# A change to a kernel

A Trainium2 kernel in raw Bass. Each change is traced through the code before it is run; then its result is given, and at the end why.

## The inputs

The reference program's inputs, by name, type and shape:

~~~text
x: float32 [16, 64, 256]
ctx_2048: float32 [16, 64, 256]
mask_BxS2_bk0: bool [16, 64]
g_xattn: float32 [2]
g_ffn: float32 [2]
L0_xattn_w: float32 [256]
L0_xattn_u: float32 [256]
L0_ffn_w_gate_up: float32 [2048, 256]
L0_ffn_w_proj: float32 [256, 1024]
L1_ffn_weight: float32 [256, 256]
L1_ffn_weight_scale: float32 []
L1_ffn_bias: float32 [256]
~~~

## The kernel

This version passes the check below. Parts that the changes do not touch are left out, as marked.

~~~python
from contextlib import ExitStack
import concourse.bass as bass
from concourse import mybir
from concourse.alu_op_type import AluOpType as ALU
ACT = mybir.ActivationFunctionType
AX_X = mybir.AxisListType.X
F32 = mybir.dt.float32
BF16 = mybir.dt.bfloat16
FP16 = mybir.dt.float16
U16 = mybir.dt.uint16
U8 = mybir.dt.uint8
P = 128
LN_EPS = 1e-5
RMS_EPS = 2.0 ** -23
GROUP = 64
SCALE_MIN = 1e-8
# ... lines 17 to 20 left out
FP8_LEAST_NORMAL = 2.0 ** -6
FP8_MAGIC = 1.5 * 2.0 ** 20
MASKED = 1e30
def gated_blocks(nc, x, ctx_in, mask, g_xattn, g_ffn, w_decay, u_bonus, w_gate_up, w_proj,
                 w_lin, w_lin_scale, b_lin, out):
    B, T, C = x.shape
    H = w_proj.shape[1]
    NTOK = B * T
    TILES = NTOK // P
    CHUNKS = 2
    TPC = TILES // CHUNKS
    CT = TPC * P
    BPC = B // CHUNKS
    CH = C // P
    HT = H // P
    RG = 4
    PAIRS = 6
    PARTS = [(0, TPC, 2), (TPC, TPC // 2, 4), (TPC + TPC // 2, TPC // 2, 6)]
    GU_PAIRS = 4
    assert (C, T, H, CT) == (256, 64, 1024, 512)
    with ExitStack() as ctx:
        def sb(name, shape, dt=F32):
            return ctx.enter_context(nc.sbuf_tensor(name, shape, dt))
        def sem(name):
            return ctx.enter_context(nc.semaphore(name))
        ps = ctx.enter_context(nc.psum_tensor("ps", [P, 8, 512], F32))
# ... lines 47 to 55 left out
        wscale = sb("wscale", [P, PAIRS, 1024], BF16)
        wmask = sb("wmask", [P, 2, 1024], BF16)
        wsign = sb("wsign", [P, 2, 1024], BF16)
        ident = sb("ident", [P, P])
# ... lines 60 to 76 left out
        tg = sb("tg", [P, 4])
# ... lines 78 to 80 left out
        GV = sb("GV", [P, CHUNKS * CH, BPC, T])
        SV = sb("SV", [P, CHUNKS * CH, CT])
        S1 = sb("S1", [P, CHUNKS * CH, CT])
# ... lines 84 to 97 left out
        hbuf = sb("hbuf", [P, 2, CT])
        sq = sb("sq", [P, 2, CT])
        sqsum = sb("sqsum", [P, CHUNKS, CT])
# ... lines 101 to 116 left out
        wls = sb("wls", [P, 1])
        wl = sb("wl", [P, CH, C])
        wl_parts = sb("wl_parts", [P, 3, CH, C], BF16)
        amax = sb("amax", [P, len(PARTS)])
        amax1 = sb("amax1", [P, 1])
        amax_all = sb("amax_all", [P, 1])
        fscale = sb("fscale", [P, 1])
        finv = sb("finv", [P, 1])
        hhi = wgu_raw.rearrange("p g r c -> p (g r c)").bitcast(FP16).rearrange("p (h j t) -> p h j t", h=CHUNKS, j=HT)
        hlo = GR.rearrange("p g k b t -> p (g k b t)").bitcast(FP16).rearrange("p (h j t) -> p h j t", h=CHUNKS, j=HT)
# ... lines 127 to 135 stand in the diff
        xq = wabs[:, 0:2, :]
        res = xs
        in_x = [sem("in_x0"), sem("in_x1")]
# ... lines 139 to 172 left out
        res_ready = [sem(f"res_ready{i}") for i in range(4)]
# ... lines 174 to 182 left out
        wsum_ps = sem("wsum_ps")
        wsc_raw = sem("wsc_raw")
        wsc_ready = sem("wsc_ready")
# ... lines 186 to 194 left out
        xnT_ps = sem("xnT_ps")
# ... lines 196 to 202 left out
        sq_ready = sem("sq_ready")
        hlo_ready = sem("hlo_ready")
        sqsum_ready = sem("sqsum_ready")
# ... lines 206 to 209 left out
        qT_ps = sem("qT_ps")
# ... lines 211 to 219 left out
        xn3T_ready = sem("xn3T_ready")
        amax_ready = sem("amax_ready")
        amax_done = sem("amax_done")
        wlT_ps = sem("wlT_ps")
# ... lines 224 to 232 stand in the diff
        out_t = out.rearrange("b t c -> (b t) c").rearrange("(i p) c -> p i c", p=P)
        wgu_t = w_gate_up.rearrange("(g r p) c -> g p r c", g=RG, p=P)
        wp_t = w_proj.rearrange("(d p) h -> p d h", p=P)
        wlin_t = w_lin.rearrange("(o p) i -> p o i", p=P)
# ... lines 237 to 242 stand in the diff
            for h in range(CHUNKS):
                sp.dma_start(xs[:, h * TPC:(h + 1) * TPC, :], x_t[:, h * TPC:(h + 1) * TPC, :]).then_inc(in_x[h], 16)
                if h == 0:
                    sp.dma_start(w_row[:, :], w_decay.rearrange("(a c) -> a c", a=1)).then_inc(in_cols, 16)
                    with nc.allow_non_contiguous_dma(reason="256 channel values onto the partitions"):
                        sp.dma_start(wcol[:, :], w_decay.rearrange("(c p) -> p c", p=P)).then_inc(in_cols, 16)
                        sp.dma_start(ucol[:, :], u_bonus.rearrange("(c p) -> p c", p=P)).then_inc(in_cols, 16)
                sp.dma_start(ctx_sb[:, h * TPC:(h + 1) * TPC, :], ctx_t[:, h * TPC:(h + 1) * TPC, :]).then_inc(in_ctx[h], 16)
                g = ROW_GROUPS[h]
                sp.dma_start(wgu_raw[:, g, :, :], wgu_t[g]).then_inc(in_wgu[g], 16)
            for g in ROW_GROUPS[2:]:
                sp.dma_start(wgu_raw[:, g, :, :], wgu_t[g]).then_inc(in_wgu[g], 16)
            sp.dma_start(wp_raw[:, :, :], wp_t).then_inc(in_wp, 16)
            sp.dma_start(wlin_raw[:, :, :], wlin_t).then_inc(in_wlin, 16)
            sp.dma_start(bias_bc[:, :], b_lin.partition_broadcast(P)).then_inc(in_bias, 16)
            for s in range(2):
# ... lines 259 to 264 stand in the diff
        def _(pool):
            own = [0]
            def link(ins):
# ... lines 268 to 270 left out
            pool.memset(ident[:, :], 0.0).then_inc(ident_0, 1)
# ... lines 272 to 284 left out
            def power(stage, first, n, count):
                tiles = slice(first, first + n)
                pool.wait_ge(mv_ready[stage], count)
                link(pool.tensor_scalar(ve[:, stage, tiles], mv[:, stage, tiles, 1], LN_EPS, 1.0, ALU.add, ALU.mult))
                pool.tensor_tensor(rstd[:, stage, tiles], ve[:, stage, tiles], minus_half[:, 0:n],
                                   ALU.pow).then_inc(rstd_ready[stage], 1)
            def quant_there_0(p):
                b = p % 2
                pool.wait_ge(wsc_ready, p + 1)
                pool.wait_ge(wsum_ps, p + 1)
                if p >= 2:
                    pool.wait_ge(wq_ready, p - 1)
                pool.tensor_tensor(wmask[:, b, :], wscale[:, p, :], wabs[:, p, :], ALU.subtract).then_inc(wdiff_ready, 1)
            def quant_there_1(p):
# ... lines 299 to 301 left out
                pool.tensor_tensor(wmask[:, b, :], wmask[:, b, :], wsign[:, b, :], ALU.mult).then_inc(wmag_ready[1], 1)
            def wkv_products(k):
# ... lines 304 to 307 left out
                pool.tensor_tensor(GV[:, k, :, 1:T], Gs[:, k, :, 1:T], v[:, :, 0:T - 1], ALU.mult).then_inc(GV_ready, 1)
            def wkv_out(k):
                pool.wait_ge(Rv_ready, k + 1)
                pool.tensor_tensor(num[:, k, :, :], num[:, k, :, :], SV[:, k, :].rearrange("p (b t) -> p b t", t=T),
                                   ALU.add).then_inc(num_ready, 1)
                pool.wait_ge(num_ready, k + 1)
                pool.wait_ge(inv_ready, k + 1)
                pool.tensor_tensor(y[:, k, :], num[:, k, :, :].rearrange("p b t -> p (b t)"), den[:, k, :],
                                   ALU.mult).then_inc(y_ready, 1)
# ... lines 317 to 319 left out
            for c in range(CH):
                pool.tensor_scalar(dec[:, c, :], dec[:, c, :], decay[:, c:c + 1], 0.0, ALU.mult,
                                   ALU.add).then_inc(dec_ready, 1)
            power(0, TPC, TPC, 2)
            wkv_products(0)
            wkv_products(1)
# ... lines 326 to 333 stand in the diff
            pool.partition_all_reduce(gmax_all[:, :], gmax[:, :], P, bass.bass_isa.ReduceOp.max).then_inc(gmax_done, 1)
            quant_there_0(3)
            quant_there_1(3)
            pool.wait_ge(in_mask, 32)
            link(pool.tensor_scalar(mask_f[:, :, :], mask_u8[:, :, :], 1.0, 0.0, ALU.mult, ALU.add))
            pool.memset(E[:, :, :], 0.0)
            pool.tensor_scalar(mask_add[:, :, :], mask_f[:, :, :], -1.0, MASKED, ALU.add, ALU.mult).then_inc(const_ready, 1)
# ... lines 341 to 343 left out
            def weight_part(n):
                if n == 0:
                    pool.wait_ge(wl_f, 1)
                    ins = pool.tensor_scalar(wl_parts[:, 0, :, :], wl[:, :, :], 1.0, 0.0, ALU.mult, ALU.add)
                elif n == 1:
                    ins = pool.tensor_tensor(wl_res[:, 0, :, :], wl[:, :, :], wl_parts[:, 0, :, :], ALU.subtract)
                elif n == 2:
                    ins = pool.tensor_scalar(wl_parts[:, 1, :, :], wl_res[:, 0, :, :], 1.0, 0.0, ALU.mult, ALU.add)
                else:
                    ins = pool.tensor_tensor(wl_parts[:, 2, :, :], wl_res[:, 0, :, :], wl_parts[:, 1, :, :], ALU.subtract)
                ins.then_inc(wl_ready, 1)
            def sum_squares(h):
# ... lines 356 to 378 stand in the diff
                pool.tensor_tensor(rinv[:, h, :], msq[:, h, :], minus_half[:, :], ALU.pow).then_inc(rinv_ready, 1)
            def add_bias(q):
                first, n, _ = PARTS[q]
                pool.wait_ge(xn_ready[3], q + 1)
                for i in range(first, first + n):
                    ins = pool.tensor_tensor(res[:, i, :], res[:, i, :], bias_g[:, :], ALU.add)
                ins.then_inc(resb_ready, 1)
            def part_power(stage, q):
                power(stage, PARTS[q][0], PARTS[q][1], q + 1)
            sum_squares(0)
            sum_squares(1)
            rms_power(1)
            part_power(2, 1)
            part_power(2, 2)
# ... lines 393 to 403 stand in the diff
            act.dma_start(gates[:, 2:4], g_ffn.partition_broadcast(P)).then_inc(in_gates, 16)
            act.dma_start(wls[:, :], w_lin_scale.partition_broadcast(P)).then_inc(in_wls, 16)
            act.wait_ge(in_gates, 32)
            act.activation(tg[:, :], gates[:, :], ACT.Tanh).then_inc(tg_ready, 1)
# ... lines 408 to 410 left out
            def front_values(h):
                for c in range(CH):
                    act.wait_ge(vT_ready, CH * h + c + 1)
                    act.activation(ctxT[:, c, h * CT:(h + 1) * CT], ps[:, 2 + c, :], ACT.Copy).then_inc(ctxT_ready, 1)
# ... lines 415 to 423 left out
            def invert(k):
                act.wait_ge(den_ready, k + 1)
                act.activation(den[:, k, :], den[:, k, :], ACT.Ln).then_inc(ln_den, 1)
                act.wait_ge(ln_den, k + 1)
                act.activation(den[:, k, :], den[:, k, :], ACT.Exp, scale=-1.0).then_inc(inv_ready, 1)
            def weights_in(p):
                act.wait_ge(wT_ps, p + 1)
                act.activation(wT[:, p, :], ps[:, 4:6, :].rearrange("p a b -> p (a b)"), ACT.Copy).then_inc(wT_ready, 1)
            def scales_in(p):
                act.wait_ge(wsum_ps, p + 1)
                act.activation(wscale[:, p, :], ps[:, 6:8, :].rearrange("p a b -> p (a b)"), ACT.Copy,
                               scale=1.0 / GROUP).then_inc(wsc_raw, 1)
            def xn_high(h):
                for c in range(CH):
                    act.wait_ge(xnT_ps, CH * h + c + 1)
                    act.activation(xhi[:, h, c, :], ps[:, 2 + c, :], ACT.Copy).then_inc(xhi_ready, 1)
# ... lines 440 to 462 stand in the diff
                b = n % 2
                act.wait_ge(gate_ps, n + 1)
                if n >= 2:
                    act.wait_ge(h_ready, n - 1)
                act.activation(sil[:, b, :], ps[:, 4 + 2 * b, :], ACT.Silu).then_inc(sil_ready, 1)
            def ffn_back(n):
# ... lines 469 to 477 stand in the diff
            def q_in(q):
                cols, n, bank = columns(q)
                for c in range(CH):
                    act.wait_ge(qT_ps, CH * q + c + 1)
                    act.activation(qT[:, c, cols], ps[:, bank + c, 0:n], ACT.Copy).then_inc(qT_ready, 1)
            for n in range(CHUNKS * HT):
# ... lines 484 to 492 stand in the diff
            def softmax_exp(q):
                first, n, _ = PARTS[q]
                act.wait_ge(scs_ready, q + 1)
# ... lines 496 to 499 left out
            def attn_in(q):
                cols, n, bank = columns(q)
                act.wait_ge(ET_ps, q + 1)
                act.activation(ET[:, cols], ps[:, bank + 1, 0:n], ACT.Copy).then_inc(ET_ready, 1)
            def xn3_in(q):
                cols, n, bank = columns(q)
                for c in range(CH):
                    act.wait_ge(xn3T_ps, CH * q + c + 1)
                    act.activation(xn3T[:, c, cols], ps[:, bank + c, 0:n], ACT.Copy).then_inc(xn3T_ready, 1)
# ... lines 509 to 513 left out
            softmax_exp(2)
            xn3_in(0)
            attn_in(1)
# ... lines 517 to 522 stand in the diff
                pe.wait_ge(in_ctx[h], 16)
                for c in range(CH):
                    if h > 0:
                        pe.wait_ge(ctxT_ready, CH * (h - 1) + c + 1)
                    for i in range(TPC):
                        t = pe.transpose(ps[:, 2 + c, i * P:(i + 1) * P],
                                         ctx_sb[:, h * TPC + i, c * P:(c + 1) * P], ident[:, :])
# ... lines 530 to 545 left out
            def weight_transposes(p):
# ... lines 547 to 553 left out
                for a in range(2):
                    for i in range(4):
                        if p < GU_PAIRS:
                            src = wgu_raw[:, g, i, a * P:(a + 1) * P]
                        else:
                            ht = 4 * (p - GU_PAIRS) + 2 * a + i // 2
                            src = wp_raw[:, i % 2, ht * P:(ht + 1) * P]
                        t = pe.transpose(ps[:, 4 + a, i * P:(i + 1) * P], src, ident[:, :])
# ... lines 562 to 569 stand in the diff
                mm.then_inc(wsum_ps, 1)
            def scale_picks():
                pe.wait_ge(wsc_ready, GU_PAIRS)
                pe.wait_ge(wT_ready, PAIRS)
                for p in range(GU_PAIRS):
                    for q in range(8):
                        n = 2 * (8 * (2 * (p % 2) + p // 2) + q)
                        mm = pe.matmul(ps[:, 5, n:n + 2], wscale[:, p, q * P:(q + 1) * P], group_pick[:, :],
                                       start=True, stop=True)
                mm.then_inc(gmax_ps, 1)
            def y_back(h):
                bank = 2 * h
                pe.wait_ge(y_ready, CH * (h + 1))
                if h == 0:
                    pe.wait_ge(R_ready, CHUNKS * CH)
                else:
                    pe.wait_ge(wl_f, 1)
                for i in range(TPC):
                    for c in range(CH):
                        o = (i % 2) * C + c * P
                        t = pe.transpose(ps[:, bank + i // 2, o:o + P], y[:, CH * h + c, i * P:(i + 1) * P], ident[:, :])
                    if i % 2:
                        t.then_inc(yT_ready, 1)
            def channel_major(stage, count, first, n, bank, ready):
                pe.wait_ge(xn_ready[stage], count)
                for c in range(CH):
                    for i in range(n):
                        t = pe.transpose(ps[:, bank + c, i * P:(i + 1) * P], xn[:, first + i, c * P:(c + 1) * P],
                                         ident[:, :])
                    t.then_inc(ready, 1)
            def gate_up(n):
# ... lines 601 to 619 left out
            def project(h, j):
                if h == 0 and j == 0:
                    pe.wait_ge(wq_ready, PAIRS)
                if h > 0 and j == 0:
                    pe.wait_ge(res_ready[2], 1)
                pe.wait_ge(hlo_ready, h * HT + j + 1)
                wp = wT[:, GU_PAIRS + j // 4, (j % 4) * C:(j % 4 + 1) * C]
                for i in range(TPC):
                    o = (i % 2) * C
                    for part, first in ((hhi, True), (hlo, False)):
                        mm = pe.matmul(ps[:, i // 2, o:o + C], part[:, h, j, i * P:(i + 1) * P], wp,
                                       start=(first and j == 0 and i % 2 == 0), stop=(not first and j == HT - 1),
                                       skip_group_check=True)
                if j == HT - 1:
                    mm.then_inc(proj_ps, 1)
            def square_sums(h):
                bank = (2, 4)[h]
                pe.wait_ge(sqsum_ready, HT * (h + 1))
# ... lines 638 to 641 left out
            def scores(q):
                first, n, bank = PARTS[q]
                pe.wait_ge(qT_ready, CH * (q + 1))
                for i in range(n):
                    for s in range(2):
                        r = (first + i) * P + 64 * s
                        for c in range(CH):
                            mm = pe.matmul(ps[64 * s:64 * s + 64, bank, i * T:(i + 1) * T],
                                           qT[:, c, r:r + 64], ctxT[:, c, r:r + 64],
                                           start=(c == 0), stop=(c == CH - 1))
                mm.then_inc(sc_ps, 1)
# ... lines 653 to 658 left out
            def attend(q):
                first, n, bank = PARTS[q]
                pe.wait_ge(sc_read, q + 1)
                pe.wait_ge(ET_ready, q + 1)
                for i in range(n):
                    o = (i % 2) * C
                    mm = pe.matmul(ps[:, bank + i // 2, o:o + C], ET[:, (first + i) * P:(first + i + 1) * P],
                                   ctx_sb[:, first + i, :], start=True, stop=True)
                mm.then_inc(att_ps, 1)
            def linear_weight():
                pe.wait_ge(in_wlin, 16)
                for c in range(CH):
                    for o in range(2):
# ... lines 672 to 677 stand in the diff
            front_values(0)
# ... lines 679 to 739 stand in the diff
            channel_major(2, 3, *PARTS[2], qT_ps)
            scores(1)
            scores(2)
            pe.wait_ge(res_ready[3], 1)
            channel_major(3, 1, *PARTS[0], xn3T_ps)
            probs_back(1)
# ... lines 746 to 765 stand in the diff
            own = [0]
            def step(ins):
                own[0] += 1
                ins.then_inc(own_v, 1)
                return own[0]
            def after(count):
                dve.wait_ge(own_v, count)
            flat = "p b t -> p (b t)"
            def ln_stats(stage, first, n):
                last = None
                for i in range(first, first + n):
                    now = step(dve.bn_stats(stats[:, i, :], res[:, i, :]))
                    if i > first:
                        after(last)
                        step(dve.bn_aggr(mv[:, stage, i - 1, :], stats[:, i - 1, :]))
                    last = now
                after(last)
                dve.bn_aggr(mv[:, stage, first + n - 1, :], stats[:, first + n - 1, :]).then_inc(mv_ready[stage], 1)
            def ln_apply(stage, first, n, count):
                dve.wait_ge(mv_ready[stage], count)
                dve.wait_ge(rstd_ready[stage], count)
                for i in range(first, first + n):
                    ins = dve.tensor_scalar(xn[:, i, :], res[:, i, :], mv[:, stage, i, 0:1], rstd[:, stage, i:i + 1],
                                            ALU.subtract, ALU.mult)
                ins.then_inc(xn_ready[stage], 1)
# ... lines 791 to 797 left out
            def wkv_denominator(k, s1):
                after(s1)
                dve.wait_ge(R_ready, k + 1)
                dve.scalar_tensor_tensor(out=den[:, k, :], in0=R[:, k, :, :].rearrange(flat), scalar=WEIGHT_CAP,
                                         in1=S1[:, k, :], op0=ALU.min, op1=ALU.add).then_inc(den_ready, 1)
            def wkv_values(k):
# ... lines 804 to 809 left out
                dve.scalar_tensor_tensor(out=num[:, k, :, :].rearrange(flat), in0=R[:, k, :, :].rearrange(flat),
                                         scalar=WEIGHT_CAP, in1=ctxT[:, c, h * CT:(h + 1) * CT], op0=ALU.min,
                                         op1=ALU.mult).then_inc(Rv_ready, 1)
# ... lines 813 to 815 left out
            def residual(stage, first, n, bank, coef, count):
                for i in range(n):
                    o = (i % 2) * C
                    ins = dve.scalar_tensor_tensor(out=res[:, first + i, :], in0=ps[:, bank + i // 2, o:o + C],
                                                   scalar=coef(first + i), in1=res[:, first + i, :],
                                                   op0=ALU.mult, op1=ALU.add)
                ins.then_inc(res_ready[stage], 1)
                dve.wait_ge(res_ready[stage], count)
            def mix_out(h):
                dve.wait_ge(tg_ready, 1)
                dve.wait_ge(yT_ready, 2 * h + 2)
                residual(1, h * TPC, TPC, 2 * h, lambda i: tg[:, 0:1], h + 1)
            def weights_abs(p):
                dve.wait_ge(wT_ready, p + 1)
# ... lines 830 to 837 stand in the diff
                dve.tensor_scalar(wsign[:, b, :].bitcast(U16), wT[:, p, :].bitcast(U16), 0x8000, None,
                                  ALU.bitwise_and).then_inc(wsign_ready, 1)
                dve.wait_ge(wsign_ready, p + 1)
                dve.tensor_tensor(wT[:, p, :].bitcast(U16), wmask[:, b, :].bitcast(U16), wsign[:, b, :].bitcast(U16),
                                  ALU.bitwise_or).then_inc(wq_ready, 1)
            def quant_mask(p):
                b = p % 2
                dve.wait_ge(wdiff_ready, POOL_PAIRS.index(p) + 1)
                dve.tensor_tensor(wsign[:, b, :], wmask[:, b, :], wabs[:, p, :], ALU.is_lt).then_inc(wmask_ready, 1)
            def quant_here(p):
                b = p % 2
                dve.wait_ge(wsc_ready, p + 1)
                dve.wait_ge(wsum_ps, p + 1)
# ... lines 851 to 856 left out
                dve.tensor_tensor(wmask[:, b, :], wmask[:, b, :], wsign[:, b, :], ALU.mult).then_inc(wmag_ready[0], 1)
            def xn_low(h):
                for c in range(CH):
                    dve.wait_ge(xhi_ready, CH * h + c + 1)
                    dve.tensor_tensor(xlo[:, h, c, :], ps[:, 2 + c, :], xhi[:, h, c, :], ALU.subtract).then_inc(xlo_ready, 1)
            def ffn_mul(n):
# ... lines 863 to 865 left out
                if n >= 2:
                    dve.wait_ge(sq_ready, n - 1)
                    dve.wait_ge(hlo_ready, n - 1)
                dve.scalar_tensor_tensor(out=hbuf[:, b, :], in0=ps[:, 5 + 2 * b, :], scalar=pscale[:, 0:1],
                                         in1=sil[:, b, :], op0=ALU.mult, op1=ALU.mult).then_inc(h_ready, 1)
            def ffn_low(n):
                h, j, b = n // HT, n % HT, n % 2
                dve.wait_ge(hhi_ready, n + 1)
                dve.tensor_tensor(hlo[:, h, j, :], hbuf[:, b, :], hhi[:, h, j, :], ALU.subtract).then_inc(hlo_ready, 1)
            def mean_square(h):
                dve.wait_ge(msq_ps, h + 1)
                dve.tensor_scalar(msq[:, h, :], ps[:, (2, 4)[h], 0:TPC], 1.0 / H, rms_eps[:, 0:1], ALU.mult,
                                  ALU.add).then_inc(msq_ready, 1)
            def ffn_coef(h):
                dve.wait_ge(rinv_ready, h + 1)
                after(step(dve.tensor_scalar(rcoef[:, h, :], rinv[:, h, :], tg[:, 2:3], None, ALU.mult)))
# ... lines 882 to 885 left out
            def softmax_in(q):
# ... lines 887 to 895 left out
                dve.tensor_tensor(scs[:, tiles, :], sc[:, tiles, :], smax[:, tiles].unsqueeze(2).broadcast_to([P, n, T]),
                                  ALU.subtract).then_inc(scs_ready, 1)
            def softmax_out(q):
                tiles = slice(PARTS[q][0], PARTS[q][0] + PARTS[q][1])
                dve.wait_ge(E_ready, 2 * (q + 1))
                after(step(dve.tensor_reduce(ssum[:, tiles], E[:, tiles, :], AX_X, ALU.add)))
                after(step(dve.reciprocal(sinv[:, tiles], ssum[:, tiles])))
                after(step(dve.scalar_tensor_tensor(out=scoef[:, tiles], in0=sinv[:, tiles], scalar=tg[:, 1:2],
                                                    in1=valid[:, tiles], op0=ALU.mult, op1=ALU.mult)))
# ... lines 905 to 928 left out
            def power_of_two():
                dve.wait_ge(gmax_done, 1)
                after(step(dve.tensor_tensor(prod[:, :], gmax_all[:, 0:1], gmax_all[:, 1:2], ALU.mult)))
                after(step(dve.tensor_scalar(pexp[:, :].bitcast(mybir.dt.uint32), prod[:, :].bitcast(mybir.dt.uint32),
                                             0x7F800000, None, ALU.bitwise_and)))
                after(step(dve.reciprocal(prod[:, :], pexp[:, :])))
                after(step(dve.tensor_scalar(pscale[:, :], prod[:, :], 0.25, None, ALU.mult)))
                dve.tensor_scalar(rms_eps[:, :], pscale[:, :], pscale[:, 0:1], RMS_EPS, ALU.mult, ALU.mult)
# ... lines 937 to 944 stand in the diff
            dve.wait_ge(in_cols, 48)
            n1 = step(dve.tensor_scalar(guard[:, :], wcol[:, :], 0.0, None, ALU.max))
            dve.tensor_scalar(decay_in[:, :], wcol[:, :], 0.0, None, ALU.min).then_inc(cols_ready, 1)
            dve.tensor_scalar(ngrow[:, :], w_row[:, :], -1.0, 0.0, ALU.mult, ALU.min).then_inc(guard_rows, 1)
            dve.wait_ge(guard_rows, 1)
            dve.tensor_copy(ngparts[:, 0, :], ngrow[:, :]).then_inc(guard_rows, 1)
            after(n1)
            dve.tensor_tensor(bonus[:, :], ucol[:, :], guard[:, :], ALU.add)
            dve.wait_ge(guard_rows, 2)
            dve.tensor_tensor(ngres[:, :], ngrow[:, :], ngparts[:, 0, :], ALU.subtract).then_inc(guard_rows, 1)
# ... lines 955 to 957 left out
            dve.tensor_tensor(ngparts[:, 2, :], ngres[:, :], ngparts[:, 1, :], ALU.subtract).then_inc(guard_rows, 1)
            dve.wait_ge(in_x[1], 16)
            ln_stats(0, TPC, TPC)
# ... lines 961 to 1034 stand in the diff
            part_stats(2, 2)
            attn_out(0)
            part_apply(2, 1)
# ... lines 1038 to 1046 left out
            softmax_out(2)
# ... lines 1048 to 1050 left out
            greatest(1)
            part_apply(3, 2)
            after(greatest(2))
# ... lines 1054 to 1089 stand in the diff
def kernel(**inputs):
    import numpy as _np
    import concourse.bacc as _bacc
# ... lines 1093 to 1102 left out
    for i, (shape, dtype) in enumerate(_OUTS):
# ... lines 1104 to 1109 left out
~~~

## The check

Each version is built for the chip and then run in the instruction-level simulator with its race detector on. The run must end, and the outputs must be finite and agree with the reference within bounds. A version can fail by a data race, a semaphore race, a deadlock, NaN or inf, wrong values, a read of memory that it has not written, or a refusal by the build. The simulator fills memory that was never written with NaN and refuses most reads of bytes that still belong to an earlier tile.

## Change 1, to the kernel above

~~~diff
--- before.py
+++ after.py
@@ -127,9 +127,10 @@
         qT = S1.rearrange("p (a b) t -> p a (b t)", a=CH)
         ET = wp_raw[:, 0, :]
         wl_res = wp_raw[:, 1, :].rearrange("p (a c o) -> p a c o", a=2, c=CH)
-        xqb, xqe = (wmask[:, n, :].rearrange("p (k t) -> p k t", k=2) for n in range(2))
-        xqm = wsign[:, 0, :].rearrange("p (k t) -> p k t", k=2)
-        xqt = GV[:, 0:2, :, :].rearrange("p k b t -> p k (b t)")
+        xqe = wmask.rearrange("p b (k t) -> p (b k) t", k=2)
+        xqm = wsign.rearrange("p b (k t) -> p (b k) t", k=2)
+        xqt = GV.rearrange("p k b t -> p k (b t)")
+        squares = [sq[:, 0, :], sq[:, 1, :], S1[:, 1, :], S1[:, 3, :]]
         num = GV
         y = SV
         xn3T = den.rearrange("p (a b) t -> p a (b t)", a=CH)
@@ -224,9 +225,13 @@
         wl_f = sem("wl_f")
         wl_ready = sem("wl_ready")
         resb_ready = sem("resb_ready")
-        xq_ready = sem("xq_ready")
+        xq_ready = [sem("xq_ready_dve"), sem("xq_ready_pool")]
         lin_ps = sem("lin_ps")
         fin_ready = sem("fin_ready")
+        last_ready = sem("last_ready")
+        finv_ready = sem("finv_ready")
+        xqb_ready = sem("xqb_ready")
+        xqt_ready = sem("xqt_ready")
         out_done = sem("out_done")
         x_t = x.rearrange("b t c -> (b t) c").rearrange("(i p) c -> p i c", p=P)
         ctx_t = ctx_in.rearrange("b t c -> (b t) c").rearrange("(i p) c -> p i c", p=P)
@@ -237,6 +242,16 @@
         mask_t = mask.rearrange("(i two) m -> two i m", two=2)
         ROW_GROUPS = [0, 2, 1, 3]
         POOL_PAIRS = (1, 3)
+        def act_scales(p):
+            return p + 1 if p == 0 else p
+        def by_half(a):
+            return a.rearrange("p (c t) -> p c t", c=CH)
+        def xqt_block(k):
+            return by_half(xqt[:, k, :])
+        def xqm_block(k):
+            return by_half(xqm[:, k, :])
+        def xq_block(k):
+            return xq[:, :, 2 * k * P:2 * (k + 1) * P]
         block = ctx.enter_context(nc.Block())
         @block.sync
         def _(sp):
@@ -259,6 +274,8 @@
                 sp.dma_start(mask_u8[64 * s:64 * s + 64, :, :], mask_t[s].partition_broadcast(64)).then_inc(in_mask, 16)
             for k in range(4):
                 sp.wait_ge(fin_ready, k + 1)
+                if k == 3:
+                    sp.wait_ge(last_ready, 1)
                 sp.dma_start(out_t[:, 2 * k:2 * k + 2, :], res[:, 2 * k:2 * k + 2, :]).then_inc(out_done, 16)
             sp.wait_ge(out_done, 64)
         @block.gpsimd
@@ -326,8 +343,8 @@
             wkv_out(0)
             wkv_out(1)
             quant_there_0(1)
+            power(1, 0, TPC, 1)
             wkv_products(2)
-            power(1, 0, TPC, 1)
             quant_there_1(1)
             wkv_products(3)
             pool.wait_ge(gmax_ready, 1)
@@ -356,23 +373,23 @@
                 for j in range(HT):
                     pool.wait_ge(sq_ready, h * HT + j + 1)
                     if j == 0:
-                        pool.tensor_scalar(sqsum[:, h, :], sq[:, 0, :], 1.0, 0.0, ALU.mult, ALU.add).then_inc(sqsum_ready, 1)
+                        pool.tensor_scalar(sqsum[:, h, :], squares[0], 1.0, 0.0, ALU.mult, ALU.add).then_inc(sqsum_ready, 1)
                     else:
                         pool.wait_ge(sqsum_ready, h * HT + j)
-                        pool.tensor_tensor(sqsum[:, h, :], sqsum[:, h, :], sq[:, j % 2, :], ALU.add).then_inc(sqsum_ready, 1)
+                        pool.tensor_tensor(sqsum[:, h, :], sqsum[:, h, :], squares[j % 4], ALU.add).then_inc(sqsum_ready, 1)
                     if h == 0 and j == 0:
                         wkv_out(2)
                     if h == 0 and j == 1:
                         wkv_out(3)
-                    if h == 0 and j == 4:
+                    if h == 0 and j == 2:
                         power(1, TPC, TPC, 2)
                     if h == 0 and j >= 4:
                         if j > 4:
                             pool.wait_ge(wl_ready, j - 4)
                         weight_part(j - 4)
-                    if h == 1 and j == 0:
+                    if h == 1 and j == 1:
                         rms_power(0)
-                    if h == 1 and j == 1:
+                    if h == 1 and j == 2:
                         power(2, 0, TPC, 1)
             def rms_power(h):
                 pool.wait_ge(msq_ready, h + 1)
@@ -393,11 +410,13 @@
             part_power(3, 0)
             add_bias(0)
             part_power(3, 1)
+            add_bias(1)
             part_power(3, 2)
             pool.wait_ge(amax_ready, 1)
             pool.partition_all_reduce(amax_all[:, :], amax1[:, :], P, bass.bass_isa.ReduceOp.max).then_inc(amax_done, 1)
-            add_bias(1)
             add_bias(2)
+            pool.wait_ge(xqt_ready, 2)
+            pool.tensor_tensor(xq_block(1), xqt_block(1), xqm_block(1), ALU.subtract).then_inc(xq_ready[1], 1)
         @block.scalar
         def _(act):
             act.dma_start(gates[:, 0:2], g_xattn.partition_broadcast(P)).then_inc(in_gates, 16)
@@ -440,23 +459,22 @@
             front_values(0)
             weights_in(0)
             front_keys(0)
+            weights_in(1)
             scales_in(0)
             invert(0)
-            weights_in(1)
             front_values(1)
             front_keys(1)
+            weights_in(2)
             invert(1)
-            scales_in(1)
-            weights_in(2)
+            weights_in(3)
             scales_in(2)
-            weights_in(3)
+            weights_in(4)
             scales_in(3)
-            weights_in(4)
+            weights_in(5)
             scales_in(4)
-            weights_in(5)
+            invert(2)
             scales_in(5)
             xn_high(0)
-            invert(2)
             invert(3)
             act.preload_act_table_set("silu_and_others")
             def ffn_front(n):
@@ -469,9 +487,9 @@
                 h, j, b = n // HT, n % HT, n % 2
                 act.wait_ge(h_ready, n + 1)
                 act.activation(hhi[:, h, j, :], hbuf[:, b, :], ACT.Copy).then_inc(hhi_ready, 1)
-                if n >= 2:
-                    act.wait_ge(sqsum_ready, n - 1)
-                act.activation(sq[:, b, :], hbuf[:, b, :], ACT.Square).then_inc(sq_ready, 1)
+                if n >= 4:
+                    act.wait_ge(sqsum_ready, n - 3)
+                act.activation(squares[n % 4], hbuf[:, b, :], ACT.Square).then_inc(sq_ready, 1)
             def columns(q):
                 first, n, bank = PARTS[q]
                 return slice(first * P, (first + n) * P), n * P, bank
@@ -484,9 +502,9 @@
                 ffn_front(n)
                 if n >= 1:
                     ffn_back(n - 1)
-                if n == 7:
+                if n == 6:
                     xn_high(1)
-                if n == HT + 4:
+                if n == HT + 5:
                     q_in(0)
             act.preload_act_table_set("natural_log_exp_and_others")
             ffn_back(CHUNKS * HT - 1)
@@ -517,6 +535,16 @@
             attn_in(2)
             xn3_in(1)
             xn3_in(2)
+            act.wait_ge(xn3T_ready, len(PARTS) * CH)
+            act.wait_ge(finv_ready, 1)
+            for k in range(4):
+                act.activation(by_half(xqe[:, k, :]), xn3T[:, :, 2 * k * P:2 * (k + 1) * P], ACT.Copy,
+                               scale=finv[:, 0:1]).then_inc(xqb_ready, 1)
+            for k in range(4):
+                act.wait_ge(lin_ps, k + 1)
+                n = 1 if k == 3 else 2
+                act.activation(res[:, 2 * k:2 * k + n, :].rearrange("p i c -> p (i c)"), ps[:, k, 0:n * C],
+                               ACT.Copy).then_inc(fin_ready, 1)
         @block.tensor
         def _(pe):
             def front_values(h):
@@ -562,8 +590,10 @@
                 t.then_inc(wT_ps, 1)
             def weight_sums(p):
                 pe.wait_ge(wabs_ready, p + 1)
-                if p > 0:
-                    pe.wait_ge(wsc_raw, p)
+                if p == 2:
+                    pe.wait_ge(wsc_ready, 2)
+                elif p > 0:
+                    pe.wait_ge(wsc_raw, act_scales(p - 1))
                 for a in range(2):
                     mm = pe.matmul(ps[:, 6 + a, :], group_ones[:, :], wabs[:, p, a * 512:(a + 1) * 512],
                                    start=True, stop=True)
@@ -672,6 +702,11 @@
                         t = pe.transpose(ps[:, 3, c * C + o * P:c * C + (o + 1) * P],
                                          wlin_raw[:, o, c * P:(c + 1) * P], ident[:, :])
                 t.then_inc(wlT_ps, 1)
+            def residual_back(k, count):
+                pe.wait_ge(resb_ready, count)
+                for i in range(2):
+                    pe.matmul(ps[:, k, i * C:(i + 1) * C], ident[:, :], res[:, 2 * k + i, :],
+                              start=(i == 0), stop=False, skip_group_check=True)
             pe.wait_ge(ident_ready, 1)
             for _ in range(WARM_UP):
                 pe.transpose(ps[:, 7, 0:P], ident[:, :], ident[:, :])
@@ -679,61 +714,62 @@
             weight_transposes(0)
             front_keys(0)
             pe.wait_ge(group_ready, 1)
+            weight_transposes(1)
             weight_sums(0)
-            weight_transposes(1)
             front_values(1)
             front_keys(1)
+            weight_transposes(2)
             weight_sums(1)
-            weight_transposes(2)
+            y_back(0)
+            weight_transposes(3)
             weight_sums(2)
-            weight_transposes(3)
-            y_back(0)
+            weight_transposes(4)
             weight_sums(3)
-            weight_transposes(4)
+            weight_transposes(5)
             weight_sums(4)
-            weight_transposes(5)
             weight_sums(5)
             scale_picks()
             channel_major(1, 1, 0, TPC, 2, xnT_ps)
-            for n in range(6):
+            gate_up(0)
+            linear_weight()
+            for n in range(1, 5):
                 gate_up(n)
-                if n == 2:
-                    linear_weight()
             y_back(1)
+            gate_up(5)
             gate_up(6)
+            pe.wait_ge(res_ready[1], 2)
+            channel_major(1, 2, TPC, TPC, 2, xnT_ps)
             project(0, 0)
             project(0, 1)
             gate_up(7)
             project(0, 2)
             project(0, 3)
             project(0, 4)
+            gate_up(HT)
             project(0, 5)
-            pe.wait_ge(res_ready[1], 2)
-            channel_major(1, 2, TPC, TPC, 2, xnT_ps)
-            gate_up(HT)
             project(0, 6)
+            gate_up(HT + 1)
             project(0, 7)
-            gate_up(HT + 1)
             square_sums(0)
             gate_up(HT + 2)
             gate_up(HT + 3)
-            channel_major(2, 1, *PARTS[0], qT_ps)
             gate_up(HT + 4)
             project(1, 0)
             project(1, 1)
-            scores(0)
             gate_up(HT + 5)
+            channel_major(2, 1, *PARTS[0], qT_ps)
             project(1, 2)
             project(1, 3)
             gate_up(HT + 6)
+            scores(0)
             project(1, 4)
             gate_up(HT + 7)
+            project(1, 5)
+            project(1, 6)
             probs_back(0)
-            project(1, 5)
-            attend(0)
-            project(1, 6)
             project(1, 7)
             square_sums(1)
+            attend(0)
             pe.wait_ge(msq_ready, 2)
             pe.wait_ge(h_ready, 2 * HT)
             channel_major(2, 2, *PARTS[1], qT_ps)
@@ -746,20 +782,26 @@
             attend(1)
             probs_back(2)
             attend(2)
+            pe.wait_ge(res_ready[2], len(PARTS))
+            residual_back(0, 1)
+            residual_back(1, 1)
             pe.wait_ge(res_ready[3], 2)
             channel_major(3, 2, *PARTS[1], xn3T_ps)
+            pe.wait_ge(xn3T_ready, CH)
+            residual_back(2, 2)
             pe.wait_ge(res_ready[3], 3)
             channel_major(3, 3, *PARTS[2], xn3T_ps)
+            residual_back(3, 3)
             pe.wait_ge(wl_ready, 4)
             for k in range(4):
-                pe.wait_ge(xq_ready, k + 1)
+                pe.wait_ge(xq_ready[k == 1], 1 if k < 2 else k)
                 for i in range(2):
                     n = 2 * k + i
                     for c in range(CH):
                         for part in range(3):
                             mm = pe.matmul(ps[:, k, i * C:(i + 1) * C], xq[:, c, n * P:(n + 1) * P],
-                                           wl_parts[:, part, c, :], start=(c == 0 and part == 0),
-                                           stop=(c == CH - 1 and part == 2))
+                                           wl_parts[:, part, c, :], start=False, stop=(c == CH - 1 and part == 2),
+                                           skip_group_check=True)
                 mm.then_inc(lin_ps, 1)
         @block.vector
         def _(dve):
@@ -830,8 +872,12 @@
                 dve.tensor_scalar(wabs[:, p, :].bitcast(U16), wT[:, p, :].bitcast(U16), 0x7FFF, None,
                                   ALU.bitwise_and).then_inc(wabs_ready, 1)
             def weights_clip(p):
-                dve.wait_ge(wsc_raw, p + 1)
+                dve.wait_ge(wsc_raw, act_scales(p))
                 dve.tensor_scalar(wscale[:, p, :], wscale[:, p, :], SCALE_MIN, None, ALU.max).then_inc(wsc_ready, 1)
+            def weights_scale(p):
+                dve.wait_ge(wsum_ps, p + 1)
+                dve.tensor_scalar(wscale[:, p, :], ps[:, 6:8, :].rearrange("p a b -> p (a b)"), 1.0 / GROUP, SCALE_MIN,
+                                  ALU.mult, ALU.max).then_inc(wsc_ready, 1)
             def quant_sign(p):
                 b = p % 2
                 dve.wait_ge(wmag_ready[p in POOL_PAIRS], sum((q in POOL_PAIRS) == (p in POOL_PAIRS) for q in range(p + 1)))
@@ -937,8 +983,8 @@
             def linear_weight():
                 dve.wait_ge(wlT_ps, 1)
                 dve.wait_ge(in_wls, 16)
-                dve.tensor_scalar(wl[:, :, :].rearrange("p c o -> p (c o)"), ps[:, 3, :], wls[:, 0:1], None,
-                                  ALU.mult).then_inc(wl_f, 1)
+                dve.tensor_scalar(wl[:, :, :].rearrange("p c o -> p (c o)"), ps[:, 3, :], wls[:, 0:1], tg[:, 3:4],
+                                  ALU.mult, ALU.mult).then_inc(wl_f, 1)
             dve.wait_ge(in_x[0], 16)
             ln_stats(0, 0, TPC)
             ln_apply(0, 0, TPC, 1)
@@ -961,74 +1007,76 @@
             weights_abs(0)
             ln_apply(0, TPC, TPC, 2)
             wkv(0)
+            weights_abs(1)
             weights_clip(0)
-            weights_abs(1)
             wkv(1)
-            weights_clip(1)
             weights_abs(2)
+            weights_scale(1)
             quant_here(0)
+            mix_out(0)
+            weights_abs(3)
             weights_clip(2)
-            weights_abs(3)
+            ln_stats(1, 0, TPC)
             quant_mask(1)
+            weights_abs(4)
+            weights_clip(3)
             wkv_denominator(2, wkv_weights(2))
-            mix_out(0)
-            ln_stats(1, 0, TPC)
+            weights_abs(5)
+            weights_clip(4)
             quant_sign(0)
-            weights_clip(3)
-            weights_abs(4)
-            weights_clip(4)
-            weights_abs(5)
             ln_apply(1, 0, TPC, 1)
+            weights_clip(5)
             wkv_denominator(3, wkv_weights(3))
-            weights_clip(5)
             gate_up_bound()
+            xn_low(0)
             quant_sign(1)
+            power_of_two()
+            quant_mask(3)
             quant_here(2)
-            xn_low(0)
-            power_of_two()
             for n in range(CHUNKS * HT):
                 ffn_mul(n)
                 if n >= 1:
                     ffn_low(n - 1)
                 if n == 0:
-                    quant_mask(3)
                     quant_sign(2)
                     wkv_values(2)
                 if n == 1:
+                    linear_weight()
                     wkv_values(3)
+                    quant_sign(3)
                 if n == 2:
                     quant_here(4)
                 if n == 3:
-                    linear_weight()
-                    quant_sign(3)
+                    mix_out(1)
+                    ln_stats(1, TPC, TPC)
+                if n == 4:
                     quant_sign(4)
-                if n == 4:
                     quant_here(5)
                 if n == 5:
+                    ln_apply(1, TPC, TPC, 2)
                     quant_sign(5)
-                    mix_out(1)
-                    ln_stats(1, TPC, TPC)
                 if n == 6:
-                    ln_apply(1, TPC, TPC, 2)
-                if n == 7:
                     xn_low(1)
                 if n == HT:
                     dve.wait_ge(const_ready, 2)
                     dve.tensor_reduce(valid[:, :], mask_f[:, :, :], AX_X, ALU.max)
-                if n == HT + 1:
+                if n == HT + 2:
                     mean_square(0)
+                if n == HT + 3:
                     ffn_coef(0)
                     ffn_out(0)
-                if n == HT + 2:
                     part_stats(2, 0)
-                if n == HT + 3:
+                if n == HT + 4:
                     part_apply(2, 0)
-                if n == HT + 5:
+                if n == HT + 6:
                     softmax_in(0)
             ffn_low(CHUNKS * HT - 1)
             softmax_out(0)
             mean_square(1)
             ffn_coef(1)
+            mean_square(1)
+            ffn_coef(1)
+            softmax_out(0)
             ffn_out(1)
             part_stats(2, 1)
             ffn_out(2)
@@ -1054,36 +1102,30 @@
             dve.tensor_reduce(amax1[:, :], amax[:, :], AX_X, ALU.max).then_inc(amax_ready, 1)
             dve.wait_ge(amax_done, 1)
             after(step(dve.tensor_scalar(fscale[:, :], amax_all[:, :], 1.0 / FP8_MAX, FP8_SCALE_MIN, ALU.mult, ALU.max)))
-            after(step(dve.reciprocal(finv[:, :], fscale[:, :])))
+            dve.reciprocal(finv[:, :], fscale[:, :]).then_inc(finv_ready, 1)
+            dve.wait_ge(finv_ready, 1)
             dve.wait_ge(xn3T_ready, len(PARTS) * CH)
-            done = {}
-            for k in range(4 + 1):
-                if k < 4:
-                    b = k % 2
-                    src = xn3T[:, :, 2 * k * P:2 * (k + 1) * P]
-                    shape = "p (c t) -> p c t"
-                    n = step(dve.tensor_scalar(xqb[:, b, :].rearrange(shape, c=CH), src, finv[:, 0:1], None, ALU.mult))
-                    after(n)
-                    n = step(dve.tensor_scalar(xqe[:, b, :].bitcast(U16), xqb[:, b, :].bitcast(U16), 0x7F80, None,
-                                               ALU.bitwise_and))
-                    after(n)
-                    n = step(dve.tensor_scalar(xqm[:, b, :], xqe[:, b, :], FP8_LEAST_NORMAL, FP8_MAGIC, ALU.max, ALU.mult))
-                    after(n)
-                    done[k] = step(dve.scalar_tensor_tensor(out=xqt[:, b, :].rearrange(shape, c=CH), in0=src,
-                                                            scalar=finv[:, 0:1],
-                                                            in1=xqm[:, b, :].rearrange(shape, c=CH),
-                                                            op0=ALU.mult, op1=ALU.add))
-                    after(done[k])
-                    dve.tensor_tensor(xq[:, :, 2 * k * P:2 * (k + 1) * P], xqt[:, b, :].rearrange(shape, c=CH),
-                                      xqm[:, b, :].rearrange(shape, c=CH), ALU.subtract).then_inc(xq_ready, 1)
-                if k >= 1:
-                    m = k - 1
-                    dve.wait_ge(lin_ps, m + 1)
-                    dve.wait_ge(resb_ready, max(m, 1))
-                    dve.scalar_tensor_tensor(out=res[:, 2 * m:2 * m + 2, :].rearrange("p i c -> p (i c)"),
-                                             in0=ps[:, m, :], scalar=tg[:, 3:4],
-                                             in1=res[:, 2 * m:2 * m + 2, :].rearrange("p i c -> p (i c)"),
-                                             op0=ALU.mult, op1=ALU.add).then_inc(fin_ready, 1)
+            def exponent(k):
+                dve.wait_ge(xqb_ready, k + 1)
+                return step(dve.tensor_scalar(xqe[:, k, :].bitcast(U16), xqe[:, k, :].bitcast(U16), 0x7F80, None,
+                                              ALU.bitwise_and))
+            def rounder(k, e):
+                after(e)
+                return step(dve.tensor_scalar(xqm[:, k, :], xqe[:, k, :], FP8_LEAST_NORMAL, FP8_MAGIC, ALU.max, ALU.mult))
+            m = rounder(0, exponent(0))
+            for k in range(4):
+                e = exponent(k + 1) if k < 3 else None
+                after(m)
+                dve.scalar_tensor_tensor(out=xqt_block(k), in0=xn3T[:, :, 2 * k * P:2 * (k + 1) * P],
+                                         scalar=finv[:, 0:1], in1=xqm_block(k), op0=ALU.mult,
+                                         op1=ALU.add).then_inc(xqt_ready, 1)
+                if k < 3:
+                    m = rounder(k + 1, e)
+                if k != 1:
+                    dve.wait_ge(xqt_ready, k + 1)
+                    dve.tensor_tensor(xq_block(k), xqt_block(k), xqm_block(k), ALU.subtract).then_inc(xq_ready[0], 1)
+            dve.wait_ge(lin_ps, 4)
+            dve.tensor_copy(res[:, TILES - 1, :], ps[:, 3, C:2 * C]).then_inc(last_ready, 1)
 _INS = ['x', 'ctx_2048', 'mask_BxS2_bk0', 'g_xattn', 'g_ffn', 'L0_xattn_w', 'L0_xattn_u', 'L0_ffn_w_gate_up',
         'L0_ffn_w_proj', 'L1_ffn_weight', 'L1_ffn_weight_scale', 'L1_ffn_bias']
 _OUTS = [((16, 64, 256), 'float32')]
~~~

### Trace

1. The diff, hunk by hunk.
- Aliases: `xqe` covers all of `wmask`, `xqm` all of `wsign`, `xqt` all of `GV`; `squares` is `sq[0]`, `sq[1]`, `S1[1]`, `S1[3]`.
- Semaphores: `xq_ready` becomes a pair; `last_ready`, `finv_ready`, `xqb_ready`, `xqt_ready` are new.
- Helpers: `act_scales`, block views.
- SP: the fourth store also waits on `last_ready`.
- Pool: `power(1, 0, ...)` moves earlier; `sum_squares` reads a ring of four; `add_bias(1)` moves up; a subtract writes `xq_block(1)`.
- ACT: front reordered, `scales_in(1)` removed; squares ring of four; `xn_high(1)` at n=6, `q_in(0)` at n=13; new tail writes `xqe` and copies banks 0-3 to `res`.
- PE: `weight_sums` waits change; `residual_back` seeds banks 0-3; schedule reordered; final matmuls use `start=False`.
- DVE: `weights_scale` reads banks 6-7; `linear_weight` folds in `tg[:, 3:4]`; schedule reordered; three calls added after the loop; quantisation rewritten; last tile copied from bank 3.

2. `wsc_raw` counts. ACT now increments for p = 0, 2, 3, 4, 5, giving values 1 to 5. `act_scales` gives 1, 2, 3, 4, 5 for those p, which `weights_clip` waits for. PE before overwriting banks 6-7: p=1 waits for 1 (`scales_in(0)`), p=2 waits `wsc_ready >= 2`, the increment of `weights_scale(1)` after `weights_clip(0)`, p=3 waits for 2, p=4 for 3, p=5 for 4. Each bank reader is covered, and `wsc_ready` still counts in order of p.

3. The hunk after the DVE loop. The context lines `softmax_out(0)`, `mean_square(1)`, `ffn_coef(1)` stay, and `mean_square(1)`, `ffn_coef(1)`, `softmax_out(0)` are added behind them with nothing removed. DVE therefore runs each twice. `msq_ready` gets: 1 from `mean_square(0)`, 2 from the first `mean_square(1)`, 3 from the second.

4. Does the first `softmax_out(0)` or `mean_square(1)` block for ever? `softmax_out(0)` needs `E_ready >= 2`, from `softmax_exp(0)`, which needs `softmax_in(0)` at n=14, which needs `scores(0)`. PE issues `scores(0)` after `gate_up(14)`; it needs `q_in(0)` at ACT n=13, which needs `channel_major(2, 1)` after `gate_up(13)`, which needs `part_apply(2, 0)` at DVE n=12. The chain runs forward. `mean_square(1)` needs `square_sums(1)`, which now precedes `attend(0)`; `attend(0)` waits only on `sc_read` and `ET_ready`. No cycle appears in the printed lines.

5. The second `mean_square(1)` against PE. It waits `msq_ps >= 2`, already met, and reads `ps[:, 4, 0:4]`. PE, after `attend(0)`, passes `pe.wait_ge(msq_ready, 2)` on the first instance's increment, passes `h_ready >= 16`, and enters `channel_major(2, 2, *PARTS[1], qT_ps)`, with bank 4 and c=0 writing `ps[:, 4, 0:256]`. Is the second read ordered before that write? `channel_major` opens with `pe.wait_ge(xn_ready[stage], count)`, here `xn_ready[2] >= 2`. That count comes from `part_apply(2, 1)`, which DVE issues after `ffn_out(1)`, `part_stats(2, 1)` and `attn_out(0)`, well behind the second read and behind `after(step(...))` waits. So bank 4 is read before it is overwritten, and it still holds the square sums. The wait `msq_ready >= 2` is met by one definite increment, since all three come from DVE in order, and no wait asks for 3.

6. The second `mean_square(1)` against Pool. It writes `msq[:, 1, :]` again. Pool's `rms_power(1)` waits `msq_ready >= 2` and reads `msq[:, 1, :]`, incrementing `rinv_ready` to 2 on completion. DVE's first `ffn_coef(1)` waits `rinv_ready >= 2` before the second `mean_square(1)` is issued. The read is thus complete before the rewrite, and the same chain orders the first write before the second. No later reader of `msq[:, 1, :]` is printed. The second `ffn_coef(1)` rewrites `rcoef[:, 1, :]` with equal values, the first having ended in `after(step(...))`; the second `softmax_out(0)` likewise recomputes from `E`, which ACT writes for other tiles only. The duplicates cost time and leave the values intact.

7. `squares` in `S1`. `S1[1]` is first written at n=2, `S1[3]` at n=3. `wkv_denominator(k)` reads `S1[k]`; k=3 is issued before the DVE loop, and the square of n waits on `h_ready`, also behind `invert(3)`, which waited `den_ready >= 4`. `qT` views `S1` as a=2, b=2: c=0 spans `S1[0:2]`, c=1 spans `S1[2:4]`, so tokens 0-511 lie in `S1[0]`, `S1[2]` and tokens 512-1023 in `S1[1]`, `S1[3]`. `q_in(0)` writes the first pair only. `q_in(1)` follows `square_sums(1)`, which waited `sqsum_ready >= 16`, so the ring is drained. Ring reuse: n=4 waits `sqsum_ready >= 1`, n=15 waits for 12 (sum of n=11); Pool reads `squares[j % 4]`, equal to `n % 4` since HT=8. The indices agree.

8. Banks 0-3 in the new PE order. `linear_weight` writes bank 3 after `gate_up(0)`, whose waits are left out; `xn_low(0)` reads that bank earlier. `y_back(1)` writes banks 2-3 after `wl_f >= 1`. `channel_major(1, 2)` waits `res_ready[1] >= 2`. `project(0, 0)` writes banks 0-1 after `wq_ready >= 6`, long after `mix_out(0)`. `square_sums(0)` writes bank 2 after `gate_up(8)`, which consumes `xlo` of half 1; its wait is left out. `channel_major(2, 1)` is behind `part_apply(2, 0)`, hence behind `mean_square(0)`. DVE's `linear_weight` reads `tg` after `mix_out(0)` waited on `tg_ready`.

9. `residual_back`. k=0, 1 wait `res_ready[2] >= 3`, so the projection is out of banks 0-1, and `resb_ready >= 1` covers tiles 0-3. k=2 waits `xn3T_ready >= 2`, so `xn3_in(0)` has left banks 2-3, and counts 2 and 3 cover tiles 4-5 and 6-7. The Trainium skill, PSUM — Partial Sum Buffer, states that a first matmul clears the whole bank's bits on the quadrants it writes, here all four, and a later one overwrites where bits are clear. i=0 clears, i=1 overwrites columns 256-511, and the final matmuls add onto both. Later transposes go to banks 4-7. The sum is `res + bias_g + xq·(wl·tg)`, the former formula.

10. The tail. `xqe` block k is 512 bf16, viewed [2, 256]; four blocks fill `wmask`. ACT writes after `finv_ready`, itself behind `wq_ready` users; `exponent(k)` waits `xqb_ready >= k+1`; `rounder` waits on it. `xq_ready[0]` counts k = 0, 2, 3 as 1, 2, 3; PE waits 1, then `xq_ready[1] >= 1`, then 2, 3. These match. Pool's subtract waits `xqt_ready >= 2`; its blocks are not rewritten.

11. Bank 3 at the end. ACT: `act.wait_ge(lin_ps, 4)`, then reads `ps[:, 3, 0:C]` on all 128 partitions. DVE: `dve.wait_ge(lin_ps, 4)`, then reads `ps[:, 3, C:2 * C]`. Both are released by the same increment; DVE waits on no `fin_ready`, ACT on no `last_ready`. The same page states that any two engines on one bank and quadrant collide, ScalarE read with VectorE read included, also on disjoint columns, and that colliding readers get wrong data. Nothing orders these two reads.

12. Weighing. The duplicated calls, the ring and the seeded accumulation close on printed waits. The one open fault is step 11: two unordered reads of bank 3 from two engines, present on every schedule. The waits of `gate_up` are left out and carry no verdict. The forecast is a PSUM bank conflict at the last evacuation, with a pass the alternative should a read pair on disjoint columns go unreported.

Verdict before the run: it fails with a data race (chance of passing: 30 in 100).

### Result

The version failed with a data race.

~~~text
PsumBankConflict: PSUM bank conflict (core 0): Activation READ(ps) and the earlier DVE READ(ps) both use PSUM bank 3, partitions 0-31, and nothing orders them: the earlier instruction is DVE instruction #285 and engine Activation is only synchronized with DVE instructions through #284.
Prior Instruction I-1847 : DVE TensorCopy wait:S[lin_ps]>=4 out=[dt.float32@xs_set+1792:[[2048, 128], [1, 256]]] in=[dt.float32@ps_set+1792:[[4096, 128], [1, 256]]]  update:S[last_ready]++1
Current Instruction I-506 : ACT Activation wait:S[lin_ps]>=4 out=[dt.float32@xs_set+1536:[[2048, 128], [1, 256]]] in=[dt.float32@ps_set+1536:[[4096, 128], [1, 256]], 0, 1, 0] func=ActivationFunctionType.Copy  update:S[fin_ready]++1
~~~

## Trying a fix

Step 11 found this fault: I-1847 on DVE (#285) and I-506 on ACT both read `ps` bank 3 after only `lin_ps` >= 4. A repair must order the reads; DVE waiting for `fin_ready` 4 keeps the split copy. Banks 0 to 2 have one final reader.

~~~diff
--- before.py
+++ after.py
@@ -1126,4 +1126,5 @@
                     dve.tensor_tensor(xq_block(k), xqt_block(k), xqm_block(k), ALU.subtract).then_inc(xq_ready[0], 1)
             dve.wait_ge(lin_ps, 4)
+            dve.wait_ge(fin_ready, 4)
             dve.tensor_copy(res[:, TILES - 1, :], ps[:, 3, C:2 * C]).then_inc(last_ready, 1)
 _INS = ['x', 'ctx_2048', 'mask_BxS2_bk0', 'g_xattn', 'g_ffn', 'L0_xattn_w', 'L0_xattn_u', 'L0_ffn_w_gate_up',
~~~

ACT raises `fin_ready` once per bank, so 4 is reached only when its read of bank 3 is complete, and DVE reads afterwards. ACT never waits for `last_ready`, so no cycle arises, and SP still waits for both copies. The remaining risk is a fault hidden behind this late stop, such as wrong values or a semaphore race around the duplicated calls; a pass is likely. Chance of passing: 88 in 100.

The patched version passed the check.

The run confirms that ordering the reads of bank 3 is enough for the check; the patched version was not run on a chip. The patch cures the fault and gives up only the overlap of the two bank 3 copies. "A repair must order the reads" is too strong: giving one engine the whole bank would also do. The older `lin_ps` wait on DVE is now redundant. The duplicated calls remain.

## Why change 1 failed

The rule is in the Trainium skill, PSUM — Partial Sum Buffer: two engines must not use one bank and quadrant at once, reads against reads and disjoint columns included. `fin_ready` and `last_ready` joined only at SP, so they ordered the store but not the reads. Before the change DVE alone evacuated `ps[:, m, :]`.

A chip is exposed too (not run): by that page an overlap raises `PSUM_COLLISION`, status 1004, and colliding readers mostly get wrong data.

The trace in hindsight. The forecast was right. Step 11 holds and decided the case. The result settles the doubt of step 12: a read pair on disjoint columns is reported. The trace named no second fault. The patched version keeps the duplicated calls of steps 3 to 6, the `squares` ring and the seeded accumulation, so the simulator accepts them; that settles nothing about the chip. Steps 4, 5, 6 and 8 rested partly on left-out lines, among them the bodies of `softmax_exp`, `part_apply` and `gate_up`. Step 8 said so and step 12 repeated it for `gate_up`; steps 4 and 6 only confined a claim to the printed lines, and step 5 did not say so.

To carry over. When a PSUM evacuation is split between ACT and DVE, check that the two parts lie in different banks or quadrants, or that one waits for the other's completion. Disjoint columns and a shared wait on the matmul's semaphore do not separate them.
